# A change to a kernel

A Trainium2 kernel in raw Bass. Each change is traced through the code before it is run; then its result is given, and at the end why.

## The inputs

The reference program's inputs, by name, type and shape:

~~~text
x: float32 [2, 384, 128, 128]
L0_conv_w_qkv: float32 [1152, 384]
L0_conv_w_dw: float32 [1152, 1, 3, 3]
L0_conv_w_proj: float32 [384, 384]
L0_conv_temperature: float32 [8, 1, 1]
L0_conv_a1: float32 [1]
L0_conv_a2: float32 [1]
L0_conv_a3: float32 [1]
L0_conv_a4: float32 [1]
L1_conv_fft_filter: float32 [384, 8, 5]
L1_conv_w_in: float32 [384, 384]
L1_conv_w_dw: float32 [384, 1, 3, 3]
L1_conv_w_out: float32 [384, 192]
~~~

## The kernel

This version passes the check below. Parts that the changes do not touch are left out, as marked.

~~~python
from contextlib import ExitStack
import numpy as np
import concourse.bass as bass
from concourse import mybir
F32 = mybir.dt.float32
F32R = mybir.dt.float32r
ALU = mybir.AluOpType
ACT = mybir.ActivationFunctionType
AX_X = mybir.AxisListType.X
P = 128
B = 2
CH = 384
T = CH // P
W = 128
# ... lines 15 to 18 left out
R = 8
CW = R * W
HALF = CW // 2
UR, UW = R + 2, W + 2
QT = 3 * CH // P
KT = 2 * CH // P
GROUP = 12
BLK = P // R
NBLK = W // BLK
GN_EPS = 1e-5
TOPK = [HC // 2, HC * 2 // 3, HC * 3 // 4, HC * 4 // 5]
RING = 5
# ... lines 31 to 34 left out
def after(engine, semaphore, value):
    if not isinstance(value, int) or value > 0:
        engine.wait_ge(semaphore, value)
def end_waits(engine, passed):
    engine.sem_inc(passed, 1)
# ... lines 40 to 72 left out
def norm_coefficients(nc, ctx, block, name, partials, group_avg, psum, out):
    def sem(what):
        return ctx.enter_context(nc.semaphore(f"{name}_{what}"))
# ... lines 76 to 82 left out
    def vector(dve):
# ... lines 84 to 90 left out
        dve.sem_inc(avg_in, 1)
# ... lines 92 to 96 left out
        dve.sem_inc(dev_in, 1)
        dve.wait_ge(dev_out, 1)
        then_wait(nc.vector.tensor_tensor(tmp[:], var[:], psum[:, 8:8 + B], ALU.add))
        nc.vector.tensor_scalar(var[:], tmp[:], GN_EPS, None, ALU.add).then_inc(root, 1)
# ... lines 101 to 104 left out
        then_wait(nc.vector.tensor_scalar(tmp[:], dev[:], -0.5, 1.5, ALU.mult, ALU.add))
# ... lines 106 to 116 left out
def two_layers(nc, x, wqkv, wdw0, wproj, temperature, a1, a2, a3, a4, filt, win, wdw1, wout,
               identity_in, group_in, forward_in, inverse_in, spread_in, out):
    H = x.shape[2]
    C = H // R
    xv, ov = (a.rearrange("b (p t) h w -> b p t (h w)", t=T) for a in (x, out))
    v_d = nc.dram_tensor("v_scratch", [B, T, P, (H + R) * W], F32).ap()
    x1_d = nc.dram_tensor("x1_scratch", [B, P, T, H * W], F32).ap()
# ... lines 124 to 126 left out
    with ExitStack() as whole:
        def keep(name, shape):
            return whole.enter_context(nc.sbuf_tensor(name, shape, F32))
        banks = whole.enter_context(nc.psum_tensor("banks", [P, 8, 512], F32))
# ... lines 131 to 135 left out
        with ExitStack() as ctx:
            def sb(name, shape):
                return ctx.enter_context(nc.sbuf_tensor(name, shape, F32))
            def sem(name):
                return ctx.enter_context(nc.semaphore(name))
# ... lines 141 to 145 left out
            vector, tensor, scalar = norm_coefficients(nc, ctx, block, "gn0", partials, group_avg,
                                                       banks[:, 0, :], gn0)
            @block.sync
            def _(sp):
                sp.dma_start(group_avg[:], group_in).then_inc(consts_loaded, 16)
                sp.dma_start(identity[:], identity_in).then_inc(consts_loaded, 16)
                for b in range(B):
                    def load(c, s):
                        after(sp, st_used, b * C + c - 1)
                        end_waits(sp, passed)
                        sp.dma_start(xs[:, s], xv[b][:, :, bass.ds(c * CW, CW)]).then_inc(st_loaded[s], 16)
                    over_chunks(sp, C, load)
                sp.wait_ge(consts_loaded, 32)
            @block.vector
            def _(dve):
                for b in range(B):
                    def stats(c, s):
                        dve.wait_ge(st_loaded[s], (c - s + b * C) * 8 + 16)
                        for t in range(T):
                            for h in range(2):
                                last = nc.vector.bn_stats(
                                    partials[:, b, bass.ds(c * (T * 12) + (t * 2 + h) * 6, 6)],
                                    xs[:, s, t, h * HALF:(h + 1) * HALF])
                        last.then_inc(st_used, 1)
# ... lines 170 to 179 left out
        with ExitStack() as ctx:
            def sb(name, shape, dtype=F32):
                return ctx.enter_context(nc.sbuf_tensor(name, shape, dtype))
            def sem(name):
                return ctx.enter_context(nc.semaphore(name))
# ... lines 185 to 189 left out
            carry = sb("carry", [P, QT, 2, W])
# ... lines 191 to 194 left out
            up = [banks[:, 2 * i:2 * i + 2, :].rearrange("p a n -> p (a n)") for i in range(2)]
            turned = banks[:, 4:6, :].rearrange("p a n -> p (a n)")
            gram_ps = banks[0:2 * HC, 6, 0:PAIRS * 2 * HC]
# ... lines 198 to 220 left out
            NC = C + 1
            CHAIN = len(DVE_TAPS)
            EARLY = CHAIN // 2
            def shifted(t, tap, rows):
                dy, dx = tap // 3, tap % 3
                return u[:, t % RING, dy:dy + rows, dx:dx + W]
            def image(ap, rows):
                return ap[:, 0:rows * W].rearrange("p (r w) -> p r w", w=W)
            def wait_slot_read(engine, g, t):
                before = max(k for k in range(-QT, t) if k % QT % RING == t % RING)
                g, tile = (g, before) if before >= 0 else (g - 1, before + QT)
                if tile < KT:
                    after(engine, turned_ready, g * KT + tile + 1)
                    after(engine, squared, g * KT + tile + 1)
                else:
                    after(engine, v_stored[tile - KT], (g + 1) * 16)
            @block.sync
            def _(sp):
# ... lines 239 to 241 left out
                def load(b, c):
                    after(sp, xn_ready, (b * C + c) * T)
                    end_waits(sp, passed)
                    sp.dma_start(xs[:], xv[b][:, :, bass.ds(c * CW, CW)]).then_inc(x_loaded, 16)
                def store_v(b, c, rows):
                    for t in range(KT, QT):
                        sp.wait_ge(y_ready, (b * NC + c) * QT + t + 1)
                        end_waits(sp, passed)
                        sp.dma_start(v_d[b, t - KT][:, bass.ds(c * CW, rows * W)],
                                     y[:, t % RING, 0:rows * W]).then_inc(v_stored[t - KT], 16)
                load(0, 0)
                for b in range(B):
                    def chunk(c, s):
                        if not (isinstance(c, int) and c == C - 1):
                            load(b, c + 1)
                        elif b + 1 < B:
                            load(b + 1, 0)
                        store_v(b, c, R)
                    over_chunks(sp, C, chunk)
                    store_v(b, C, 1)
                for t in range(T):
                    sp.wait_ge(v_stored[t], B * NC * 16)
            @block.tensor
            def _(pe):
                pe.wait_ge(split, 2)
                for b in range(B):
                    def turn(c, t, rows):
                        g = b * NC + c
                        pe.wait_ge(y_ready, g * QT + t + 1)
                        after(pe, turned_kept, g * KT + t)
                        for i in range(rows):
                            last = nc.tensor.transpose(turned[:, i * P:(i + 1) * P],
                                                       y[:, t % RING, i * W:(i + 1) * W], identity[:])
                        last.then_inc(turned_ready, 1)
                    def multiply_gram(c, rows):
                        g = b * NC + c
                        pe.wait_ge(turned_kept, (g + 1) * KT)
                        after(pe, gram_added, g)
                        for p in range(PAIRS):
                            pair = slice(p * 2 * HC, (p + 1) * 2 * HC)
                            for i in range(rows):
                                last = nc.tensor.matmul(gram_ps[:, pair], qkT[:, 0, i, pair], qkT[:, 1, i, pair],
                                                        start=(i == 0), stop=(i == rows - 1))
                        last.then_inc(gram_ready, 1)
                    def chunk(c, s):
                        first = isinstance(c, int) and c == 0
                        pe.wait_ge(xn_ready, (b * C + c + 1) * T)
                        for t in range(QT):
                            m = (b * C + c) * QT + t
                            after(pe, carried_out, m - 1)
                            for h in range(2):
                                to = up[(s * QT + t) % 2][:, h * HALF:(h + 1) * HALF]
                                for k in range(T):
                                    for i, (w, xp) in enumerate(((w_high, x_high), (w_low, x_high), (w_high, x_low))):
                                        last = nc.tensor.matmul(
                                            to, w[:, k, t * P:(t + 1) * P], xp[:, s, k, h * HALF:(h + 1) * HALF],
                                            start=(k == 0 and i == 0), stop=(k == T - 1 and i == 2))
                            last.then_inc(up_ready, 1)
                            if t >= LAG:
                                turn(c, t - LAG, R)
                            elif QT - LAG + t < KT and not first:
                                turn(c - 1, QT - LAG + t, R)
                            elif t == KT - QT + LAG and not first:
                                multiply_gram(c - 1, R)
                    over_chunks(pe, C, chunk)
# ... lines 307 to 313 left out
            def _(act):
                act.wait_ge(weights_loaded, 32)
                act.wait_ge(cleared, 2)
                for b in range(B):
                    def keep(c, t, rows):
                        g = b * NC + c
                        act.wait_ge(turned_ready, g * KT + t + 1)
                        after(act, gram_ready, g)
                        nc.scalar.copy(qkT[:, t // T, 0:rows, t % T * P:(t % T + 1) * P],
                                       turned[:, 0:rows * P].rearrange("p (r d) -> p r d", d=P)).then_inc(turned_kept, 1)
                    def square(c, t, rows):
                        q = (b * NC + c) * KT + t
                        act.wait_ge(y_ready, (b * NC + c) * QT + t + 1)
                        after(act, squared, q)
                        nc.scalar.activation(junk[:, 0:rows * W], y[:, t % RING, 0:rows * W], ACT.Square,
                                             accum_out=squares[:, b, t, bass.ds(c, 1)]).then_inc(squared, 1)
                    def multiply(c, t, rows):
                        g = b * NC + c
# ... lines 332 to 335 left out
                        after(act, added, 2 * (n - 2))
                        for k, tap in enumerate(ACT_TAPS):
                            to = y[:, t % RING, :] if k == 0 else z[:, t % 3, k - 1, :]
                            nc.scalar.activation(image(to, rows), shifted(t, tap, rows), ACT.Copy,
                                                 scale=taps[:, t, tap:tap + 1]).then_inc(products, 1)
                    def chunk(c, s):
                        first = isinstance(c, int) and c == 0
                        for t in range(QT):
                            g = b * NC + c
# ... lines 345 to 347 left out
                            after(act, y_ready, n - LAG + 1)
                            rows_in = up[(s * QT + t) % 2].rearrange("p (r w) -> p r w", w=W)
                            nc.scalar.copy(u[:, t % RING, 2:UR, 1:1 + W], rows_in).then_inc(u_written, 1)
# ... lines 351 to 354 left out
                            elif QT - LAG + t - 1 < KT and not first:
# ... lines 356 to 358 left out
                            elif QT + t - LAG < KT and not first:
                                square(c - 1, QT + t - LAG, R)
                            multiply(c, t, R)
                    over_chunks(act, C, chunk)
# ... lines 363 to 373 left out
            def _(pool):
# ... lines 375 to 377 left out
                def carry_in(b, c, t):
                    n = (b * NC + c) * QT + t
                    after(pool, y_ready, n - LAG + 1)
                    top = u[:, t % RING, 0:2, 1:1 + W]
                    if isinstance(c, int) and c == 0:
# ... lines 383 to 385 left out
                    if isinstance(c, int) and c == C:
                        pool.wait_ge(u_written, n)
                        nc.gpsimd.memset(u[:, t % RING, 2, 1:1 + W], 0.0).then_inc(u_written, 1)
                    end_waits(pool, passed)
                    nc.gpsimd.tensor_copy(top, carry[:, t, :, :]).then_inc(carried_in, 1)
                def split_low(i, s, k):
                    pool.wait_ge(normalised, 2 * i + 2)
                    after(pool, up_ready, (i - 1) * QT)
# ... lines 394 to 398 left out
                for b in range(B):
                    def steps(c, s, rows):
                        fixed = isinstance(c, int)
                        for t in range(QT):
                            n = (b * NC + c) * QT + t
                            if t + 1 < QT:
                                carry_in(b, c, t + 1)
                            elif not (fixed and c == C):
                                carry_in(b, c + 1, 0)
                            elif b + 1 < B:
                                carry_in(b + 1, 0, 0)
                            pool.wait_ge(products, 3 * n + 3)
                            to = y[:, t % RING, 0:rows * W]
                            for k in range(2):
                                nc.gpsimd.tensor_tensor(to, to, z[:, t % 3, k, 0:rows * W], ALU.add).then_inc(added, 1)
                                pool.wait_ge(added, 2 * n + k + 1)
                            if t in (3, 4, 5):
                                if not (fixed and c >= C - 1):
                                    split_low(b * C + c + 1, 1 - s, t - 3)
                                elif c == C and b + 1 < B:
# ... lines 419 to 422 left out
            def _(dve):
# ... lines 424 to 429 left out
                def normalise(b, c, s):
                    i = b * C + c
                    dve.wait_ge(x_loaded, 16 * (i + 1))
                    after(dve, up_ready, (i - 1) * QT)
                    for to in (x_high[:, s], xs[:]):
                        nc.vector.tensor_scalar(to, xs[:], gn0[:, b, 0:1], gn0[:, b, 1:2],
                                                ALU.subtract, ALU.mult).then_inc(normalised, 1)
                def add_gram(b, c):
                    dve.wait_ge(gram_ready, b * NC + c + 1)
                    after(dve, gram_added, b * NC + c)
                    total = gram[0:2 * HC, b, :]
                    nc.vector.tensor_tensor(total, total, gram_ps, ALU.add).then_inc(gram_added, 1)
                def add_tap(b, c, t, k, rows):
                    n = (b * NC + c) * QT + t
                    if k == 0:
                        dve.wait_ge(added, 2 * n + 2)
                    elif k <= EARLY:
# ... lines 447 to 449 left out
                    done = (early_taps if k < EARLY else late_taps if k < CHAIN - 1
                            else cut if isinstance(c, int) and c == 0 else y_ready)
                    to = image(y[:, t % RING, :], rows)
                    tap = DVE_TAPS[k]
                    nc.vector.scalar_tensor_tensor(to, shifted(t, tap, rows), taps[:, t, tap:tap + 1], to,
                                                   ALU.mult, ALU.add).then_inc(done, 1)
# ... lines 456 to 458 left out
                for b in range(B):
                    def steps(c, s, rows):
                        fixed = isinstance(c, int)
                        for t in range(QT):
                            if t + 1 < QT:
                                following = (b, c, t + 1, rows)
                            elif not (fixed and c == C):
# ... lines 466 to 473 left out
                            to = image(y[:, t % RING, :], rows)
                            if fixed and c == 0:
                                dve.wait_ge(cut, b * QT + t + 1)
                                nc.vector.memset(to[:, 0, :], 0.0).then_inc(y_ready, 1)
                            if t == 5 and not (fixed and c == 0):
                                add_gram(b, c - 1)
                            if t == 1:
                                if not (fixed and c >= C - 1):
                                    normalise(b, c + 1, 1 - s)
                                elif c == C and b + 1 < B:
# ... lines 484 to 487 left out
        with ExitStack() as ctx:
            def sb(name, shape):
                return ctx.enter_context(nc.sbuf_tensor(name, shape, F32))
            def sem(name):
                return ctx.enter_context(nc.semaphore(name))
# ... lines 493 to 557 left out
            def _(act):
# ... lines 559 to 561 left out
                for n in range(NB):
                    last = nc.scalar.activation(expd[:, n, :], logits[:, n, :], ACT.Exp, bias=lowered[:, n:n + 1])
                last.then_inc(t_exp, 1)
                for n in range(NB):
                    act.wait_ge(t_mt, n + 1)
                    nc.scalar.copy(mt[:, n, :], banks[:, n, 0:CH]).then_inc(t_mt_kept, 1)
            @block.tensor
            def _(pe):
                pe.wait_ge(t_diag, 1)
                pe.wait_ge(t_loaded, 16 * 8)
                for n in range(NB):
                    nc.tensor.matmul(banks[:, n, 0:CH], diag[:, n, :], wp[:, n % PAIRS, :],
                                     start=True, stop=True).then_inc(t_mt, 1)
            @block.vector
            def _(dve):
# ... lines 577 to 587 left out
                dve.sem_inc(t_zeroed, 1)
# ... lines 589 to 594 left out
                then_wait(nc.vector.tensor_scalar(nt0[:], rn[:], -0.5, 1.5, ALU.mult, ALU.add))
# ... lines 596 to 621 left out
                for i in range(1, K4):
                    settle([nc.vector.scalar_tensor_tensor(mixed[:, n, :], masked[:, i, n, :], sums[:, i, n:n + 1],
                                                           mixed[:, n, :], ALU.mult, ALU.add) for n in range(NB)])
                settle([nc.vector.tensor_copy(diag[s * SLOT:s * SLOT + HC, :, s * SLOT:s * SLOT + HC],
                                              mixed[s * SLOT:s * SLOT + HC]) for s in range(2)])
                dve.sem_inc(t_diag, 1)
        with ExitStack() as ctx:
            def sb(name, shape):
                return ctx.enter_context(nc.sbuf_tensor(name, shape, F32))
            def sem(name):
                return ctx.enter_context(nc.semaphore(name))
# ... lines 633 to 636 left out
            up = [banks[:, 2 * i:2 * i + 2, :].rearrange("p a n -> p (a n)") for i in range(2)]
# ... lines 638 to 643 left out
            vector, tensor, scalar = norm_coefficients(nc, ctx, block, "gn1", partials, group_avg,
                                                       banks[:, 7, :], gn1)
            @block.sync
            def _(sp):
                for b in range(B):
                    sp.dma_start(mix[:, b], mix_d[b].rearrange("(k p) o -> p k o", p=P)).then_inc(mix_loaded, 16)
                for b in range(B):
                    def load(c, s):
                        i = b * C + c
                        after(sp, mixed_ready, (i - 1) * T)
                        end_waits(sp, passed)
                        sp.dma_start(vs[:, s], v_d[b].rearrange("t p n -> p t n")[:, :, bass.ds(c * CW + W, CW)]
                                     ).then_inc(v_loaded[s], 16)
                        after(sp, counted, (i - 1) * T)
                        end_waits(sp, passed)
                        after(sp, x1_stored[s], (b * C + c - s) * 8)
                        end_waits(sp, passed)
                        sp.dma_start(xs[:, s], xv[b][:, :, bass.ds(c * CW, CW)]).then_inc(x_loaded[s], 16)
                    over_chunks(sp, C, load)
            @block.tensor
            def _(pe):
                pe.wait_ge(mix_loaded, 16 * B)
                for b in range(B):
                    def chunk(c, s):
                        pe.wait_ge(v_loaded[s], (b * C + c - s) * 8 + 16)
                        for m in range(T):
                            i = (b * C + c) * T + m
                            after(pe, x1_ready, i - 1)
                            for h in range(2):
                                for k in range(T):
                                    last = nc.tensor.matmul(
                                        up[(s * T + m) % 2][:, h * HALF:(h + 1) * HALF],
                                        mix[:, b, k, m * P:(m + 1) * P], vs[:, s, k, h * HALF:(h + 1) * HALF],
                                        start=(k == 0), stop=(k == T - 1))
                            last.then_inc(mixed_ready, 1)
                    over_chunks(pe, C, chunk)
                tensor(pe)
            @block.scalar
            def _(act):
                for b in range(B):
                    def store(c, s):
                        act.wait_ge(x1_ready, (b * C + c + 1) * T)
                        end_waits(act, passed)
                        act.dma_start(x1_d[b][:, :, bass.ds(c * CW, CW)], xs[:, s]).then_inc(x1_stored[s], 16)
                    over_chunks(act, C, store)
                for s in range(2):
                    act.wait_ge(x1_stored[s], B * C * 8)
                scalar(act)
            @block.vector
            def _(dve):
                for b in range(B):
                    def chunk(c, s):
                        dve.wait_ge(x_loaded[s], (b * C + c - s) * 8 + 16)
                        for m in range(T):
                            i = (b * C + c) * T + m
                            dve.wait_ge(mixed_ready, i + 1)
                            nc.vector.tensor_tensor(xs[:, s, m, :], up[(s * T + m) % 2], xs[:, s, m, :],
                                                    ALU.add).then_inc(x1_ready, 1)
                            dve.wait_ge(x1_ready, i + 1)
                            for h in range(2):
                                last = nc.vector.bn_stats(
                                    partials[:, b, bass.ds(c * (T * 12) + (m * 2 + h) * 6, 6)],
                                    xs[:, s, m, h * HALF:(h + 1) * HALF])
                            last.then_inc(counted, 1)
                    over_chunks(dve, C, chunk)
                dve.wait_ge(counted, B * C * T)
                vector(dve)
        with ExitStack() as ctx:
            def sb(name, shape):
                return ctx.enter_context(nc.sbuf_tensor(name, shape, F32))
            def sem(name):
                return ctx.enter_context(nc.semaphore(name))
            NC = C + 1
            H2 = CH // 2
            REST = H2 - P
            wi = sb("wi", [P, T, CH])
            wo = sb("wo", [P, 2, CH])
            taps = sb("taps1", [P, T, 9])
            forward, inverse = sb("forward", [P, P]), sb("inverse", [P, P])
            half_filter = sb("half_filter", [R * (R // 2 + 1), CH])
            spread = sb("spread", [R * (R // 2 + 1), P])
            filt_sb = sb("filt_sb", [P, CH])
            xw = sb("f_xw", [P, 2, T, CW])
            xn = sb("f_xn", [P, 2, T, CW])
            xr = sb("f_xr", [P, 2, T, CW])
            pixels = sb("pixels", [P, 2, CH])
            spectra = sb("spectra", [P, 2, CH])
            u = sb("f_u", [P, 2, T, UR, UW])
            z = sb("f_z", [P, T, 2, CW])
            y = sb("f_y", [P, 2, T, CW])
            aside = sb("aside", [REST, CW])
            f_weights, filter_ready, f_cleared = sem("f_weights"), sem("f_filter"), sem("f_cleared")
            passed = sem("f_passed")
            x_loaded = [sem("f_x0"), sem("f_x1")]
            r_loaded = [sem("f_r0"), sem("f_r1")]
            o_stored = [sem("f_o0"), sem("f_o1")]
            xn_ready = sem("f_xn_ready")
            s1_ready = sem("f_s1")
            pixels_kept = sem("f_pixels")
            coef_ready = sem("f_coef")
            filtered = sem("f_filtered")
            inv_ready = sem("f_inv")
            u_written = sem("f_u_written")
            window_ready = sem("f_window")
            products = sem("f_products")
            added = sem("f_added")
            early_taps = sem("f_early_taps")
            late_taps = sem("f_late_taps")
            y_ready = sem("f_y_ready")
            gelu_done = sem("f_gelu")
            gated = sem("f_gated")
            out_ready = sem("f_out")
            summed = sem("f_summed")
            block = ctx.enter_context(nc.Block())
            CHAIN = len(DVE_TAPS)
            EARLY = CHAIN // 2
# ... lines 760 to 766 stand in the diff
            def rows_of(ap, rows):
                return ap[:, 0:rows * W].rearrange("p (r w) -> p r w", w=W)
            def over_slots(engine, body):
                over_chunks(engine, C, body, alone=2)
                for k in range(C, C + 4):
                    body(k, k % 2)
            def alive(k, chunk, end):
                return not isinstance(k, int) or 0 <= chunk < end
            def block_of(k, j):
                return alive(k, k if j >= 0 else k - 1, C)
            def stored(b, i, c=0, s=0):
                return (b * (C // 2 + (1 - i)) * 16) + (c - s) * 8
            def height(k, chunk):
                return 1 if isinstance(k, int) and chunk == C else R
            @block.sync
            def _(sp):
                loads = [(wi[:], win.rearrange("(p t) o -> p t o", t=T)), (wo[:, 0, :], wout[0:P]),
                         (wo[0:REST, 1, :], wout[P:H2]), (taps[:], wdw1.rearrange("(t p) k -> p t k", p=P)),
                         (forward[:], forward_in), (inverse[:], inverse_in),
                         (half_filter[:], filt), (spread[:], spread_in)]
                for to, source in loads:
                    sp.dma_start(to, source).then_inc(f_weights, 16)
                sp.wait_ge(f_cleared, 2)
                def load(b, c, s):
                    after(sp, xn_ready, (b * C + c - 1) * T)
                    end_waits(sp, passed)
                    sp.dma_start(xw[:, s], x1_d[b][:, :, bass.ds(c * CW, CW)]).then_inc(x_loaded[s], 16)
# ... lines 794 to 812 stand in the diff
                            end_waits(sp, passed)
                            if isinstance(k, int) and k == 1:
                                sp.dma_start(xr[:, 1 - s, :, W:], x1_d[b][:, :, 0:CW - W]).then_inc(r_loaded[1 - s], 16)
                            else:
                                sp.dma_start(xr[:, 1 - s, :, 0:rows * W],
                                             x1_d[b][:, :, bass.ds((k - 1) * CW - W, rows * W)]).then_inc(r_loaded[1 - s], 16)
                    over_slots(sp, slot)
                for i in range(2):
                    sp.wait_ge(o_stored[i], stored(B, i))
            @block.tensor
            def _(pe):
                pe.wait_ge(f_weights, 16 * 8)
                nc.tensor.matmul(banks[:, 7, 0:CH], spread[:], half_filter[:], start=True, stop=True).then_inc(filter_ready, 1)
                pe.wait_ge(filter_ready, 2)
                for b in range(B):
                    def slot(k, s):
                        if alive(k, k, C):
                            pe.wait_ge(xn_ready, (b * C + k + 1) * T)
                        for j in range(NBLK):
                            q = (b * C + k) * NBLK + j
                            if block_of(k, j):
                                after(pe, pixels_kept, q - 1)
                                for t in range(T):
                                    last = nc.tensor.matmul(s1_ps[j % 2], xn[:, s, t, j * P:(j + 1) * P], wi[:, t, :],
                                                            start=(t == 0), stop=(t == T - 1))
                                last.then_inc(s1_ready, 1)
                            if block_of(k, j - 1):
                                pe.wait_ge(pixels_kept, q)
                                after(pe, filtered, q - 2)
                                nc.tensor.matmul(coef_ps[(j - 1) % 2], forward[:], pixels[:, (j - 1) % 2, :],
                                                 start=True, stop=True).then_inc(coef_ready, 1)
                            if block_of(k, j - 2):
                                pe.wait_ge(filtered, q - 1)
                                after(pe, u_written, q - 3)
                                for t in range(T):
                                    last = nc.tensor.matmul(
# ... lines 849 to 868 stand in the diff
                act.wait_ge(filter_ready, 1)
                nc.scalar.copy(filt_sb[:], banks[:, 7, 0:CH]).then_inc(filter_ready, 1)
                act.wait_ge(f_weights, 16 * 8)
                act.wait_ge(f_cleared, 2)
                for b in range(B):
                    def multiply(k, s, t):
                        if not alive(k, k - 1, NC):
                            return
                        rows = height(k, k - 1)
                        g = b * NC + k - 1
                        n = g * T + t
# ... lines 880 to 886 stand in the diff
                            nc.scalar.activation(rows_of(to, rows), shifted(t, 1 - s, tap, rows), ACT.Copy,
                                                 scale=taps[:, t, tap:tap + 1]).then_inc(products, 1)
                    def slot(k, s):
                        for j in range(NBLK):
                            q = (b * C + k) * NBLK + j
                            if block_of(k, j):
                                act.wait_ge(s1_ready, q + 1)
                                after(act, coef_ready, q - 1)
                                nc.scalar.copy(pixels[:, j % 2, :], s1_ps[j % 2]).then_inc(pixels_kept, 1)
                            if block_of(k, j - 2):
                                if j == 2:
                                    past = 0 if isinstance(k, int) and k == 0 else 1
                                    after(act, y_ready, (b * NC + k - past) * T)
                                    after(act, window_ready, b * NC + k)
                                act.wait_ge(inv_ready, q - 1)
                                at = 1 + (j - 2) % NBLK * BLK
                                nc.scalar.copy(u[:, s if j >= 2 else 1 - s, :, 2:UR, at:at + BLK],
                                               inv_ps[j % 2].rearrange("p (t r w) -> p t r w", t=T, r=R)
                                               ).then_inc(u_written, 1)
                            if j in (2, 4, 6):
                                multiply(k, s, j // 2 - 1)
                            if j in (2, 3) and alive(k, k - 2, NC):
                                g = b * NC + k - 2
                                n = height(k, k - 2) * W
                                if j == 2:
                                    act.wait_ge(y_ready, (g + 1) * T)
                                    nc.scalar.activation(y[:, s, 0, 0:n], y[:, s, 0, 0:n], ACT.Gelu)
                                else:
                                    nc.scalar.activation(y[0:REST, s, 2, 0:n], y[0:REST, s, 2, 0:n], ACT.Gelu)
                                    after(act, gated, g)
                                    nc.scalar.copy(aside[:, 0:n], y[REST:2 * REST, s, 2, 0:n]).then_inc(gelu_done, 1)
                    over_slots(act, slot)
            @block.gpsimd
            def _(pool):
                nc.gpsimd.memset(u[:], 0.0).then_inc(f_cleared, 1)
                nc.gpsimd.memset(xr[:], 0.0).then_inc(f_cleared, 1)
                pool.wait_ge(f_cleared, 2)
                for b in range(B):
                    def slot(k, s):
                        if alive(k, k, NC):
                            g = b * NC + k
                            past = g if isinstance(k, int) and k == 0 else g - 1
                            after(pool, y_ready, past * T)
                            after(pool, products, past * T * 3)
                            if isinstance(k, int) and k == 0:
                                nc.gpsimd.memset(u[:, s, :, 0:2, :], 0.0).then_inc(window_ready, 1)
                            else:
                                pool.wait_ge(u_written, (b * C + k) * NBLK)
                                if height(k, k) == 1:
                                    nc.gpsimd.memset(u[:, s, :, 2, :], 0.0)
                                end_waits(pool, passed)
                                nc.gpsimd.tensor_copy(u[:, s, :, 0:2, :], u[:, 1 - s, :, R:UR, :]).then_inc(window_ready, 1)
                        if alive(k, k - 1, NC):
                            size = height(k, k - 1) * W
                            for t in range(T):
                                n = (b * NC + k - 1) * T + t
                                pool.wait_ge(products, 3 * n + 3)
                                for i in range(2):
                                    nc.gpsimd.tensor_tensor(y[:, 1 - s, t, 0:size], y[:, 1 - s, t, 0:size],
                                                            z[:, t, i, 0:size], ALU.add).then_inc(added, 1)
                                    pool.wait_ge(added, 2 * n + i + 1)
                    over_slots(pool, slot)
            @block.vector
            def _(dve):
                dve.wait_ge(f_weights, 16 * 8)
                dve.wait_ge(filter_ready, 2)
                LATE = CHAIN - EARLY - 1
                order = [(0, k) for k in range(EARLY)]
                for t in range(T):
                    for k in range(EARLY, CHAIN):
                        order.append((t, k))
                        if t + 1 < T and k - EARLY < EARLY:
                            order.append((t + 1, k - EARLY))
                ahead = order[:12]
                behind = order[12:]
                def normalise(b, c, s):
                    dve.wait_ge(x_loaded[s], (c - s + b * C) * 8 + 16)
                    after(dve, s1_ready, (b * C + c - 1) * NBLK)
                    for t in range(T):
                        nc.vector.tensor_scalar(
                            xn[:, s, t, :].rearrange("p (j r w) -> p r j w", r=R, w=BLK),
                            xw[:, s, t, :].rearrange("p (r j w) -> p r j w", r=R, w=BLK),
                            gn1[:, b, 0:1], gn1[:, b, 1:2], ALU.subtract, ALU.mult).then_inc(xn_ready, 1)
                normalise(0, 0, 0)
                for b in range(B):
                    def add_taps(k, chunk, s, some):
                        g = b * NC + chunk
                        rows = height(k, chunk)
                        for t, i in some:
                            n = g * T + t
                            if i == 0:
                                dve.wait_ge(added, 2 * n + 2)
                            elif i <= EARLY:
                                dve.wait_ge(early_taps, n * EARLY + i)
                            else:
                                dve.wait_ge(late_taps, n * LATE + i - EARLY)
                            done = early_taps if i < EARLY else late_taps if i < CHAIN - 1 else y_ready
                            tap = DVE_TAPS[i]
# ... lines 985 to 1005 stand in the diff
                                nc.vector.tensor_tensor(spectra[:, j % 2, :], coef_ps[j % 2], filt_sb[:],
                                                        ALU.mult).then_inc(filtered, 1)
                            if j < 2 and alive(k, k - 2, NC):
                                add_taps(k, k - 2, s, behind[3 * j:3 * j + 3])
                            if j == 2:
                                if alive(k, k + 1, C):
                                    normalise(b, k + 1, 1 - s)
                                elif isinstance(k, int) and k == C + 1 and b + 1 < B:
                                    normalise(b + 1, 0, 0)
                            if j == 4 and alive(k, k - 2, NC):
                                g = b * NC + k - 2
                                size = height(k, k - 2) * W
                                dve.wait_ge(gelu_done, g + 1)
                                nc.vector.tensor_tensor(y[:, s, 0, 0:size], y[:, s, 0, 0:size], y[:, s, 1, 0:size], ALU.mult)
# ... lines 1020 to 1026 stand in the diff
           L0_conv_a3, L0_conv_a4, L1_conv_fft_filter, L1_conv_w_in, L1_conv_w_dw, L1_conv_w_out):
    import concourse.bacc as _bacc
    from concourse.bass_utils import run_bass_kernel_spmd as _run
    half = CH // 2
    hidden = [*range(0, P), *range(half, half + P), *range(P, half), *range(half + P, CH)]
    columns = [T * m + t for t in range(T) for m in range(P)]
    forward, inverse, spread = spectrum_constants()
    group = (np.arange(P)[:, None] // (GROUP // T) == np.arange(P)[None, :] // (GROUP // T))
    arrays = {
        "x": x,
        "wqkv": L0_conv_w_qkv.T,
        "wdw0": L0_conv_w_dw.reshape(3 * CH, 9),
        "wproj": L0_conv_w_proj.T[:, columns],
        "temperature": L0_conv_temperature,
        "a1": L0_conv_a1, "a2": L0_conv_a2, "a3": L0_conv_a3, "a4": L0_conv_a4,
        "filt": L1_conv_fft_filter.reshape(CH, -1).T[:, hidden],
        "win": L1_conv_w_in.T[:, hidden],
        "wdw1": L1_conv_w_dw.reshape(CH, 9)[hidden],
        "wout": L1_conv_w_out.T[:, columns],
        "identity": np.eye(P, dtype=np.float32),
        "group": group.astype(np.float32) * np.float32(T / GROUP),
        "forward": forward, "inverse": inverse, "spread": spread,
    }
    arrays = {f"in_{name}": np.ascontiguousarray(a) for name, a in arrays.items()}
    nc = _bacc.Bacc("TRN2", target_bir_lowering=False, num_devices=1)
    args = [nc.dram_tensor(name, a.shape, mybir.dt.from_np(a.dtype), kind="ExternalInput").ap()
            for name, a in arrays.items()]
    out = nc.dram_tensor("out", x.shape, F32, kind="ExternalOutput").ap()
    two_layers(nc, *args, out)
    r = _run(nc, [arrays], core_ids=[0])
    return r.results[0]["out"]
~~~

## The check

Each version is built for the chip and then run in the instruction-level simulator with its race detector on. The run must end, and the outputs must be finite and agree with the reference within bounds. A version can fail by a data race, a semaphore race, a deadlock, NaN or inf, wrong values, a read of memory that it has not written, or a refusal by the build. The simulator fills memory that was never written with NaN and refuses most reads of bytes that still belong to an earlier tile. The race detector takes semaphore waits and drains, with what follows from them, as order. Queue order serves between TensorE's matmuls and transposes, except in the row-tile case below; on another engine it does not order a compute instruction's write after an earlier compute instruction's read, whatever the distance. It also counts as data races, when nothing orders them, two engines on one PSUM bank and 32-partition quadrant, reads included; two matmuls from different row tiles of one tiling mode into one bank and quadrant; and two Pool instructions in which different Q7 cores both read or both write the same 16 partitions, the cores being counted from each operand's start partition. A wait on an engine's compute instruction covers its earlier compute instructions. Most reads of SBUF or PSUM bytes last written under another tensor's name are refused, padding included.

## Change 1, to the kernel above

~~~diff
--- before.py
+++ after.py
@@ -760,7 +760,9 @@
             s1_ps = [banks[:, i, 0:CH] for i in (0, 1)]
             coef_ps = [banks[:, i, 0:CH] for i in (2, 3)]
             inv_ps = [banks[:, i, 0:CH] for i in (4, 5)]
-            out_ps = banks[:, 6:8, :].rearrange("p a n -> p (a n)")
+            OUTS = 2 * T
+            OUT_AT, OUT_LATE = {5: [0], 6: [1], 7: [2]}, {0: [3], 1: [4, 5]}
+            SUM_AT, SUM_LATE = {6: [0], 7: [1]}, {0: [2], 1: [3], 2: [4], 3: [5]}
             def shifted(t, s, tap, rows):
                 dy, dx = tap // 3, tap % 3
                 return u[:, s, t, dy:dy + rows, dx:dx + W]
@@ -794,19 +796,19 @@
                 load(0, 0, 0)
                 for b in range(B):
                     def slot(k, s):
+                        if alive(k, k + 1, C):
+                            load(b, k + 1, 1 - s)
+                        elif isinstance(k, int) and k == C and b + 1 < B:
+                            load(b + 1, 0, 0)
                         if alive(k, k - 3, NC):
                             rows = height(k, k - 3)
-                            sp.wait_ge(summed, (b * NC + k - 2) * T)
+                            sp.wait_ge(summed, (b * NC + k - 2) * OUTS)
                             end_waits(sp, passed)
                             if isinstance(k, int) and k == 3:
                                 sp.dma_start(ov[b][:, :, 0:CW - W], xr[:, 1 - s, :, W:]).then_inc(o_stored[1 - s], 16)
                             else:
                                 sp.dma_start(ov[b][:, :, bass.ds((k - 3) * CW - W, rows * W)],
                                              xr[:, 1 - s, :, 0:rows * W]).then_inc(o_stored[1 - s], 16)
-                        if alive(k, k + 1, C):
-                            load(b, k + 1, 1 - s)
-                        elif isinstance(k, int) and k == C and b + 1 < B:
-                            load(b + 1, 0, 0)
                         if alive(k, k - 1, NC):
                             rows = height(k, k - 1)
                             after(sp, o_stored[1 - s], stored(b, 1 - s, k - 1, 1 - s))
@@ -849,20 +851,20 @@
                                         inv_ps[j % 2][:, t * P:(t + 1) * P], spectra[:, j % 2, t * P:(t + 1) * P],
                                         inverse[:], start=True, stop=True)
                                 last.then_inc(inv_ready, 1)
-                            if j >= NBLK - T and alive(k, k - 2, NC):
-                                m = j - (NBLK - T)
-                                g = b * NC + k - 2
-                                rows = height(k, k - 2)
-                                if m == 0:
-                                    pe.wait_ge(gated, g + 1)
-                                after(pe, summed, g * T + m)
-                                for h in range(2 if rows == R else 1):
-                                    n = HALF if rows == R else W
-                                    nc.tensor.matmul(out_ps[:, h * HALF:h * HALF + n], wo[:, 0, m * P:(m + 1) * P],
-                                                     y[:, s, 0, h * HALF:h * HALF + n], start=True, stop=False)
-                                    last = nc.tensor.matmul(out_ps[:, h * HALF:h * HALF + n], wo[0:REST, 1, m * P:(m + 1) * P],
-                                                            y[0:REST, s, 2, h * HALF:h * HALF + n], start=False, stop=True)
-                                last.then_inc(out_ready, 1)
+                            for chunk, at, halves in ((k - 2, s, OUT_AT.get(j, [])), (k - 3, 1 - s, OUT_LATE.get(j, []))):
+                                for w in halves if alive(k, chunk, NC) else []:
+                                    g = b * NC + chunk
+                                    m, h = w // 2, w % 2
+                                    n = HALF if height(k, chunk) == R else W
+                                    from_ = 0 if n == W else h * HALF
+                                    if w == 0:
+                                        pe.wait_ge(gated, g + 1)
+                                    after(pe, summed, g * OUTS + w - 1)
+                                    to = banks[:, 6 + w % 2, 0:n]
+                                    nc.tensor.matmul(to, wo[:, 0, m * P:(m + 1) * P], y[:, at, 0, from_:from_ + n],
+                                                     start=True, stop=False)
+                                    nc.tensor.matmul(to, wo[0:REST, 1, m * P:(m + 1) * P], y[0:REST, at, 2, from_:from_ + n],
+                                                     start=False, stop=True).then_inc(out_ready, 1)
                     over_slots(pe, slot)
             @block.scalar
             def _(act):
@@ -880,7 +882,7 @@
                         if t == 0:
                             act.wait_ge(u_written, (b * C + k) * NBLK if rows == R else (b + 1) * C * NBLK)
                             act.wait_ge(window_ready, g + 1)
-                            after(act, out_ready, (g - 1) * T if alive(k, k - 3, NC) else b * NC * T)
+                            after(act, out_ready, (g - 1) * OUTS if alive(k, k - 3, NC) else b * NC * OUTS)
                         after(act, added, 2 * (n - T + 1))
                         for i, tap in enumerate(ACT_TAPS):
                             to = y[:, 1 - s, t, :] if i == 0 else z[:, t, i - 1, :]
@@ -985,21 +987,24 @@
                             to = rows_of(y[:, s, t, :], rows)
                             nc.vector.scalar_tensor_tensor(to, shifted(t, s, tap, rows), taps[:, t, tap:tap + 1], to,
                                                            ALU.mult, ALU.add).then_inc(done, 1)
-                    def add_residual(k, chunk, s, m):
+                    def add_residual(k, chunk, s, w):
                         g = b * NC + chunk
-                        size = height(k, chunk) * W
-                        if m == 0:
+                        if w == 0:
                             dve.wait_ge(r_loaded[s], stored(b, s, chunk, s) + 16)
-                        dve.wait_ge(out_ready, g * T + m + 1)
-                        nc.vector.tensor_tensor(xr[:, s, m, 0:size], out_ps[:, 0:size], xr[:, s, m, 0:size],
-                                                ALU.add).then_inc(summed, 1)
+                        dve.wait_ge(out_ready, g * OUTS + w + 1)
+                        if height(k, chunk) == 1 and w % 2:
+                            dve.sem_inc(summed, 1)
+                            return
+                        n = HALF if height(k, chunk) == R else W
+                        to = xr[:, s, w // 2, w % 2 * HALF:w % 2 * HALF + n]
+                        nc.vector.tensor_tensor(to, banks[:, 6 + w % 2, 0:n], to, ALU.add).then_inc(summed, 1)
                     def slot(k, s):
                         for j in range(NBLK):
                             q = (b * C + k) * NBLK + j
-                            if j == 0 and alive(k, k - 3, NC):
-                                add_residual(k, k - 3, 1 - s, 2)
-                            if j in (6, 7) and alive(k, k - 2, NC):
-                                add_residual(k, k - 2, s, j - 6)
+                            for w in SUM_LATE.get(j, []) if alive(k, k - 3, NC) else []:
+                                add_residual(k, k - 3, 1 - s, w)
+                            for w in SUM_AT.get(j, []) if alive(k, k - 2, NC) else []:
+                                add_residual(k, k - 2, s, w)
                             if block_of(k, j):
                                 dve.wait_ge(coef_ready, q + 1)
                                 after(dve, inv_ready, q - 1)
@@ -1020,7 +1025,7 @@
                                 nc.vector.tensor_tensor(y[0:REST, s, 2, 0:size], y[0:REST, s, 2, 0:size],
                                                         aside[:, 0:size], ALU.mult).then_inc(gated, 1)
                             if j >= 3 and alive(k, k - 1, NC):
-                                at = [0, 3, 5, 7, 9, 12]
+                                at = [0, 3, 4, 7, 10, 12]
                                 add_taps(k, k - 1, 1 - s, ahead[at[j - 3]:at[j - 2]])
                     over_slots(dve, slot)
 def kernel(x, L0_conv_w_qkv, L0_conv_w_dw, L0_conv_w_proj, L0_conv_temperature, L0_conv_a1, L0_conv_a2,
~~~

### Trace

1. The diff, hunk by hunk.
- Hunk 1: `out_ps` goes; `OUTS = 6` and four tables place half-tiles w = 0..5 at steps j.
- Hunk 2: SP issues `load` before the store; the store waits `summed >= (b*NC+k-2)*OUTS`.
- Hunk 3: PE writes half w into `banks[:, 6 + w % 2]`, reading `y[:, at]`; w = 0..2 in slot chunk+2 (j = 5, 6, 7), w = 3..5 in slot chunk+3 (j = 0, 1, 1); waits `gated`, `summed`; one `out_ready` per w.
- Hunk 4: ScalarE's `out_ready` wait is scaled by `OUTS`.
- Hunk 5: `add_residual` works per half: w = 0, 1 in slot chunk+2 (j = 6, 7), w = 2..5 in slot chunk+3 (j = 0..3); a `dve.sem_inc(summed, 1)` for odd w of the one-row chunk.
- Hunk 6: tap split `at` changes.

Constants: R = 8, CW = 1024, HALF = 512, BLK = 16, NBLK = 8, T = 3, NC = C + 1. The body of `over_chunks` is left out.

2. Banks 6 and 7. Let i = g*6 + w. PE writes bank `6 + w % 2` after `after(pe, summed, g * OUTS + w - 1)`, which is summed >= i-1: sums 0..i-2 are done. Sum i-2 is the last reader of that bank, since OUTS is even and parity carries over chunks. DVE reads after `out_ready >= i + 1`. Write i+2 needs summed >= i+1, so sum i is complete. For i = 0, 1 the wait is skipped; bank 7's filter copy is covered by `pe.wait_ge(filter_ready, 2)`. Each group has `start=True` on its first matmul, output at most [128, 512] fp32, one bank. The two matmuls have K = 128 and K = 64 from partition 0, both starting in row 0. With plain instruction increments the alternation is closed.

3. Late PE reads of `y[:, 1 - s]` in slot k for chunk k-3. ScalarE overwrites `y[:, 1 - s, 0]` in `multiply(k, s, 0)` at j = 2 for chunk k-1, g = b*NC+k-1. Its wait is `out_ready >= (g-1)*6 = (b*NC+k-2)*6`, all six halves of chunk k-3. For k = 3, b = 0: 6, halves 0..5 of chunk 0. Tiles t = 1, 2 follow on the same queue after that wait. For k = 1, 2 the value is `b*NC*6`, the whole previous batch. The overwrite cannot pass the reads.

4. A cycle from step 3? ScalarE at slot k, j = 2 needs PE's w = 5 at j = 1. PE's w = 3 (j = 0) needs sum 1 (slot k-1, j = 7). w = 4 needs sum 2 (DVE j = 0, which needs out 2 from PE slot k-1, j = 7). w = 5 needs sum 3 (DVE j = 1 head, needing out 3 and the end of DVE j = 0). DVE j = 0 waits `coef_ready >= q + 1`, produced by PE at j = 1 in the `block_of(k, j - 1)` part, before the output loop; that needs `pixels_kept >= q`, ScalarE j = 0. DVE j = 0 taps of chunk k-2 need `added` from slot k-1. DVE j = 1 then sums w = 3 ahead of its own `coef_ready` wait, so PE leaves j = 1. At j = 5..7: w = 0 needs `gated` (DVE j = 4) and sum 4 of the previous chunk (j = 2); w = 1 needs sum 5 (j = 3); w = 2 at j = 7 needs sum 0, at the head of DVE j = 6, reached once DVE j = 5 has the coefficient from PE j = 6. Sum 1 at DVE j = 7 needs out 1 (PE j = 6), and DVE j = 6 needs PE j = 7's coefficient, issued before w = 2. Every wait has an earlier producer.

5. SP order. `load(b, k+1)` waits `xn_ready >= (b*C+k)*T`, chunk k-1 normalised, the last reader of `xw[:, 1-s]`. The store then waits for sum 5 of chunk k-3 (DVE slot k, j = 3). DVE's `normalise` at j = 2 needs that load, so the load has to stand first, and it does. The `xr[:, 1-s]` reload for chunk k-1 follows the store and is needed only at slot k+1, j = 6. At k = C+1 `normalise(b+1, 0, 0)` needs the load issued at the head of slot C. The last store, k = C+3, waits `(b+1)*NC*6`, which equals the count of increments. No deadlock here.

6. Tap split: pieces 0:3, 3:4, 4:7, 7:10, 10:12 cover `ahead` once, in the same order; each tap keeps its own waits. Only placement moves.

7. Full chunks, values: w maps to m = w//2, h = w%2; PE reads columns `h*HALF`, DVE adds into `xr[:, s, w//2, w%2*HALF:+512]`. All 3 x 1024 columns are covered once. In slot chunk+3 the slot index `1 - s` equals chunk%2, as `s` did in slot chunk+2.

8. The one-row chunk C, g = b*NC+C. PE computes both even and odd w from columns 0:128 (`from_ = 0`), written by the one-row taps. DVE adds even w from bank 6 into `xr[..., 0:128]`. For odd w it runs `dve.wait_ge(out_ready, ...)` then `dve.sem_inc(summed, 1)`. Does this increment keep order with the previous sum's `then_inc(summed, 1)`?

9. Run it with base G = 6g. Slot C+2, j = 6: sum 0 is issued as a `tensor_tensor` reading bank 6, incrementing on completion. No block is alive in that slot; `alive(k, k-1, NC)` is false for k-1 = C+1; so nothing stands between it and j = 7: wait `out_ready >= G+2`, then `sem_inc`. Out 1 needs only summed >= G, so it can be complete before sum 0 is issued. The Trainium skill, PSUM — Partial Sum Buffer, states that a sequencer instruction waits only for earlier instructions to be dispatched, not completed, so an increment on it is no completion signal. No `dve.wait_ge(summed, ...)` precedes the `sem_inc`. Summed can thus reach G+1 from the `sem_inc` while sum 0 still reads bank 6.

10. Who waits for G+1: PE's w = 2 at j = 7, `after(pe, summed, g * OUTS + w - 1)` = G+1, then a matmul into bank 6. That wait can be met by sum 0's increment or by the `sem_inc`. The same holds for w = 4 (G+3: sum 2 at slot C+3 j = 0, `sem_inc` at j = 1). The store's wait for G+6 needs all six and is sound. With PE ahead, both `out_ready` waits pass at once, and the `sem_inc` lands before the 128-column add ends.

11. Weighing. Steps 2 to 7 close for full chunks. The fault sits in chunk C of batch 0: two unordered increments of `summed` can each satisfy PE's wait at G+1. Its consequence would be a PE write on bank 6 against a DVE read, a data race, but the ambiguous wait comes before that matmul and is structural on every schedule. The forecast is a semaphore race on `summed`, with a bank 6 data race as second.

Verdict before the run: it fails with a semaphore race (chance of passing: 22 in 100).

### Result

The version failed with a semaphore race.

~~~text
SemaphoreRace: DVE (I-17102) increments semaphore 191:f_summed from 97 to 98 and is not ordered after PE (I-13414)'s wait for it >= 97, which can be met by DVE (I-17100) (incremented it to 97) and also by this update: on hardware the wait may pass after either.
~~~

## Trying a fix

Steps 9 and 10 found it: I-17100 is sum 0 (96 to 97), I-17102 is the `sem_inc` (97 to 98), I-13414 is PE's wait before w = 2. The `sem_inc` must wait for sum 0's increment; w = 3 and 5 share the line.

~~~diff
--- before.py
+++ after.py
@@ -994,4 +994,5 @@
                         dve.wait_ge(out_ready, g * OUTS + w + 1)
                         if height(k, chunk) == 1 and w % 2:
+                            dve.wait_ge(summed, g * OUTS + w)
                             dve.sem_inc(summed, 1)
                             return
~~~

Before odd w, DVE has issued sums 0..w-1, so `summed >= g * OUTS + w` is reachable without PE and adds no cycle. The bare increment then follows every increment that PE's wait counted, and bank 6 is rewritten only after its reader ended. Totals stay six per chunk. The remaining risk is a fault hidden behind this one, such as an order between the bare increment and the next sum's; that looks small, since the next sum issues later. Chance of passing: 87 in 100.

The patched version passed the check.

The pass confirms that ordering the bare increment after the earlier sums removes the race, and that no second fault shows in this check; the patched version was not run on a chip. It cures the fault and keeps the whole change. What it gives up is DVE running ahead of its own add before each skipped half of the one-row chunk. The one line serves w = 1, 3 and 5, and the printed code shows no other place to mend.

## Why change 1 failed

The Trainium skill, PSUM — Partial Sum Buffer, gives the rule: a sequencer's increment waits for earlier instructions to be dispatched, not completed. Before the change every `summed` increment rode on a `tensor_tensor`, so none could overtake an add.

A chip can be harmed too (not run): PE's w = 2 matmul could write bank 6 while sum 0 reads it, which that page describes as a collision giving an error and wrong reads.

The trace in hindsight. Steps 9 and 10 decided it. Step 11 places the fault too narrowly in batch 0: chunk C of batch 1 runs the same lines and has it too. The bank 6 data race of step 11 is a consequence of the same ambiguous wait; the patched version closes it with the added wait.

The pass settles deadlock and values in the simulator only. Steps 4 and 5 assumed that the left-out `over_chunks` runs slots in order with s = k % 2.

To carry over. Where a change skips an instruction and keeps the count with a bare `sem_inc` on a semaphore that earlier instructions raise by `then_inc`, check each waiter's value for two increments that could meet it. An increment that the wait does not count is safe if it is ordered after the increments that the wait counts, as by the added wait here, or after the wait itself.
